# A change to a kernel

A Trainium2 kernel in raw Bass. Each change is traced through the code before it is run; then its result is given, and at the end why.

## The inputs

The reference program's inputs, by name, type and shape:

~~~text
x: float32 [6250, 256]
src: int32 [106250]
dst: int32 [106250]
node_type_24: int32 [6250]
L0_gnn_emb: float32 [24, 256]
L0_gnn_le_W1: float32 [1024, 512]
L0_gnn_le_b1: float32 [1024]
L0_gnn_ln_g: float32 [1024]
L0_gnn_ln_b: float32 [1024]
L0_gnn_le_W2: float32 [256, 1024]
L0_gnn_le_b2: float32 [256]
L0_gnn_W1: float32 [256, 256]
L0_gnn_al1: float32 [4, 64]
L0_gnn_ar1: float32 [4, 64]
L0_gnn_b1: float32 [256]
L0_gnn_W2: float32 [256, 256]
L0_gnn_al2: float32 [4, 64]
L0_gnn_ar2: float32 [4, 64]
L0_gnn_b2: float32 [256]
L0_ffn_W_fx: float32 [256, 512]
L0_ffn_b_fx: float32 [512]
L0_ffn_W_x: float32 [256, 512]
L0_ffn_b_x: float32 [512]
L0_ffn_W_slice: float32 [64, 64]
L0_ffn_b_slice: float32 [64]
L0_ffn_W_q: float32 [64, 64]
L0_ffn_W_k: float32 [64, 64]
L0_ffn_W_v: float32 [64, 64]
L0_ffn_W_out: float32 [512, 256]
L0_ffn_b_out: float32 [256]
L0_ffn_temperature: float32 [1, 8, 1, 1]
~~~

## The kernel

This version passes the check below. Parts that the changes do not touch are left out, as marked.

~~~python
from contextlib import ExitStack
import concourse.bass as bass
from concourse import mybir
ALU = mybir.AluOpType
ACT = mybir.ActivationFunctionType
AX = mybir.AxisListType
F32 = mybir.dt.float32
BF16 = mybir.dt.bfloat16
# ... lines 9 to 14 stand in the diff
CLASSES = 24
FF = 1024
NT = -(-N // P)
TAIL = N - (NT - 1) * P
TPB = 32
BP = TPB * HEADS
ET = 832
EP = ET * P
NB = ET // TPB
PAIRS = NB // 2
DUOS = TPB // 2
DUOS_HELD = 4
EPP = EP // P
ROW = D + 2 * HEADS
NW = NT * P + P
BIG = 1e30
LN_EPS = 1e-5
SLOPE = 0.2
# ... lines 33 to 38 stand in the diff
    def sem(self, name):
        return self.ctx.enter_context(self.nc.semaphore(name))
    def sb(self, name, shape, dt=F32):
        return self.ctx.enter_context(self.nc.sbuf_tensor(name, shape, dt))
def sems(nc, ctx, *names):
# ... lines 44 to 49 stand in the diff
    for j in range(-4, 1):
        step(j, j % 4)
    with eng.Fori(0, (NT - 5) // 4) as k:
# ... lines 53 to 56 left out
def by_four(eng, step):
    with eng.Fori(0, NT // 4) as k:
# ... lines 59 to 63 left out
def constants_and_weights(c):
    nc, d = c.nc, c.d
    with ExitStack() as ctx:
        def sb(name, shape, dt=F32):
            return ctx.enter_context(nc.sbuf_tensor(name, shape, dt))
# ... lines 69 to 71 left out
        table = sb("table", [96, FF])
# ... lines 73 to 95 left out
        (dst_in, src_in, seq_in, table_in, fold_in, late_in, attn_in, emb_in, pool_done, v_step, p_step, a_step,
         zeroed, equal) = sems(
# ... lines 98 to 102 left out
        PE = ["base", "lasts", "rel0", "rel4", "src0", "src4", "table", "attn1", "attn2",
              "fused0", "fused1", "fused2", "fused3", "fused4", "fused5", "fused6", "fused7", "bias1"]
# ... lines 105 to 107 left out
        def edges_of(t, n, eng, done):
            eng.dma_start(t[:, 0:WHOLE, :], d[n][0:WHOLE * P, :].rearrange("(g p) e -> p g e", p=P)).then_inc(done, 16)
            eng.dma_start(t[0:LEFT, WHOLE, :], d[n][WHOLE * P:ET, :]).then_inc(done, 16)
        with nc.Block(no_gpsimd_drain=True) as block:
            @block.sync
            def _(sp):
# ... lines 114 to 138 left out
            def _(act):
                edges_of(src_i, "src", act, src_in)
                act.wait_ge(pool_done, 2)
                with nc.allow_non_contiguous_dma(reason="short vectors"):
                    for i in range(2):
                        for j, a in enumerate(("al", "ar")):
                            for u in range(2):
                                to = attn[i][u * HID:(u + 1) * HID].rearrange("p k a -> p (k a)")
                                at = HEADS * j + u
# ... lines 148 to 150 left out
                    act.dma_start(seq[:], bass.AP(dst_at.tensor, dst_at.offset, [[EPP, P], [1, EPP + 1]])).then_inc(seq_in, 16)
# ... lines 152 to 154 left out
                A(c.base_bc[:, 512:ET], pm[3][:, 0:ET - 512], ACT.Copy).then_inc(a_step, 1)
                act.wait_ge(p_step, pe_at["lasts"])
                A(ends[:, 1:513], pm[4][0:HEADS, :], ACT.Copy)
                A(ends[:, 513:ET + 1], pm[5][0:HEADS, 0:ET - 512], ACT.Copy).then_inc(a_step, 1)
                act.wait_ge(p_step, pe_at["rel0"])
                A(c.rel[:, 0:512], pm[7][:], ACT.Copy).then_inc(a_step, 1)
                act.wait_ge(p_step, pe_at["rel4"])
                A(c.rel[:, 512:ET], pm[1][:, 0:ET - 512], ACT.Copy).then_inc(a_step, 1)
                for k in range(8):
                    act.wait_ge(p_step, pe_at[f"fused{k}"])
                    A(c.fused[:, k, :], pm[4 + k % 2][:, 0:ROW], ACT.Copy).then_inc(a_step, 1)
                act.wait_ge(p_step, pe_at["bias1"])
                A(c.bias1[:], pm[6][:, 0:ROW], ACT.Copy).then_inc(a_step, 1)
            @block.gpsimd
            def _(pool):
# ... lines 170 to 193 left out
            def _(dve):
# ... lines 195 to 246 left out
                for to, e in ((same[:, 0, :], 0), (c.single[:], 1)):
                    V.tensor_tensor(to, c.base_bc[0:HEADS, :], ends[:, e:e + ET], ALU.is_equal).then_inc(equal, 1)
# ... lines 249 to 270 left out
            def _(pe):
                M, T = nc.tensor.matmul, nc.tensor.transpose
# ... lines 273 to 275 left out
                for t, at, m in ((firsts, 2, P), (lasts, 4, HEADS)):
                    pe.wait_ge(v_step, v_at["firsts" if at == 2 else "lasts"])
# ... lines 278 to 281 left out
                for t, banks, after in ((rel_f, (7, 1), "rel"), (src_f, (6, 0), "src")):
                    pe.wait_ge(v_step, v_at[after])
                    for half in range(2):
                        for g in range(4 * half, min(7, 4 * half + 4)):
                            rows = min(P, ET - g * P)
# ... lines 287 to 317 left out
def encode(c):
    nc, d = c.nc, c.d
    with ExitStack() as ctx:
        def sb(name, shape, dt=F32):
            return ctx.enter_context(nc.sbuf_tensor(name, shape, dt))
# ... lines 323 to 329 left out
        fe = [sb(f"fe{i}", [P, ROW]) for i in range(2)]
# ... lines 331 to 334 left out
        rows = [sb(f"rows{i}", [P, P], I32) for i in range(2)]
# ... lines 336 to 342 left out
        in_ = sems(nc, ctx, "x_in0", "x_in1")
        stored = sems(nc, ctx, "fe_stored0", "fe_stored1")
        scattered = sems(nc, ctx, "er_scattered0", "er_scattered1")
        found = sems(nc, ctx, "rows_in0", "rows_in1")
        (chain, xn_ready, hot_ready, z_half, xT_done, xT_ready, z_done, var_x, std_x, var_z, std_z, scale_z, zn_ready,
         zT_done, yT_ready, fe_done, fe_ready, tile_ready, start_ready) = sems(
# ... lines 349 to 351 left out
        free_x, counted, zeroed = sems(nc, ctx, "free_x", "counted", "zeroed2")
        with nc.Block(no_gpsimd_drain=True) as block:
            @block.sync
            def _(sp):
                def store(j, q):
                    sp.wait_ge(fe_ready, j + 1)
                    sp.dma_start(d["table1"][bass.ds(j * P, P), :], fe[q][:]).then_inc(stored[q], 16)
                def load(j, q, n=P):
                    sp.wait_ge(free_x, j + 1)
                    sp.dma_start(x[q][0:n, :], d["x"][bass.ds(j * P, n), :]).then_inc(in_[q], 16)
                    at = d["labels"]
                    sp.dma_start(lab[q][:], at[bass.ds(j * P, P)].unsqueeze(0).broadcast_to([96, P])).then_inc(in_[q], 16)
# ... lines 364 to 368 left out
                for o in range(0, flat, 2048):
                    w = min(2048, flat - o)
                    sp.dma_start(v[:, o:o + w], c.acc[:, 0, 0:w]).then_inc(zeroed, 16)
# ... lines 372 to 385 left out
            def _(pool):
                def fetch(j, q):
                    pool.wait_ge(tile_ready, j + 1)
                    pool.nop(nofuse=True)
                    nc.gpsimd.indirect_dma_start(
                        out=rows[q][:], out_offset=None, in_=d["dst"],
                        in_offset=bass.IndirectOffsetOnAxis(ap=tile_i[q][:], axis=0)).then_inc(found[q], 16)
                def scatter(j, q, n=P):
                    pool.wait_ge(fe_ready, j + 1)
                    pool.wait_ge(start_ready, j + 1)
                    pool.nop(nofuse=True)
                    nc.gpsimd.indirect_dma_start(
                        out=d["er_start1"], out_offset=bass.IndirectOffsetOnAxis(ap=start_i[q][0:n, :], axis=0),
                        in_=fe[q][0:n, D + HEADS:ROW], in_offset=None).then_inc(scattered[q], 16)
# ... lines 400 to 410 left out
                for q in range(2):
                    pool.wait_ge(scattered[q], 16 * len(range(q, NT, 2)))
            @block.vector
            def _(dve):
                V = nc.vector
                def stats_x(j, q):
                    dve.wait_ge(in_[q], 16 * (2 * (j // 2) + 2) if isinstance(j, int) else (j + 2 - q) * 16)
# ... lines 418 to 454 left out
                def edge_start(j, q):
                    if not known_below(j, 2):
                        dve.wait_ge(scattered[q], (j - q) * 8)
                    dve.wait_ge(found[q], 16 * (j // 2 + 1) if isinstance(j, int) else (j + 2 - q) * 8)
# ... lines 459 to 466 left out
                def features(j, q):
                    if not known_below(j, 2):
                        dve.wait_ge(stored[q], (j - q) * 8)
                        dve.wait_ge(scattered[q], (j - q) * 8)
                    dve.wait_ge(fe_done, j + 1)
                    V.tensor_tensor(fe[q][:], p_fe[:, 0:ROW], c.bias1[:], ALU.add).then_inc(fe_ready, 1)
# ... lines 473 to 493 left out
            def _(act):
# ... lines 495 to 499 left out
                def copy_x(j, q):
                    act.wait_ge(xT_done, j + 1)
                    A(xnT[q][:], p_xT[:, 0:D], ACT.Copy).then_inc(xT_ready, 1)
# ... lines 503 to 534 left out
            def _(pe):
                M, T = nc.tensor.matmul, nc.tensor.transpose
# ... lines 537 to 557 left out
                def fe_mm(j, q):
                    pe.wait_ge(yT_ready, 2 * j + 2)
                    if not known_below(j, 1):
                        pe.wait_ge(fe_ready, j)
# ... lines 562 to 576 left out
                with pe.Fori(1, (NT - 3) // 2) as k:
                    tile(2 * k + 1, 1)
                    tile(2 * k + 2, 0)
                tile(NT - 2, 1, ahead=1)
                tile(NT - 1, 0, ahead=0)
# ... lines 582 to 595 stand in the diff
        def sb(name, shape, dt=F32):
            return ctx.enter_context(nc.sbuf_tensor(f"{name}_{layer}", shape, dt))
        def two(name, shape, dt=F32):
            return [sb(f"{name}{i}", shape, dt) for i in range(2)]
        rows = two("rows", [P, TPB, ROW])
        scaled = sb("scaled", [P, DUOS_HELD, 2, D])
        window = sb("window", [P, DUOS_HELD, 2, P])
        idx_now = two("idx_now", [P, TPB], I32)
        er = two("er_now", [BP, P])
        el = sb("el", [P, BP])
        dst_i = two("dst_i", [BP, P + 2], I32)
# ... lines 607 to 618 left out
        carried = sb("carried", [HEADS, NB * TPB + 1])
        sums = sb("sums", [HEADS, NB * TPB + 1])
# ... lines 621 to 626 left out
        fade_t = sb("fade_t", [BP, TPB])
        fades = two("fades", [P, 2, TPB])
        room = rows[1][:].rearrange("p t r -> p (t r)")
# ... lines 630 to 635 stand in the diff
        p_w = [ctx.enter_context(nc.psum_tensor(f"p_w{i}_{layer}", [P, 512], F32)) for i in range(2)]
        turned_e, e, run_max, node_max = (p_e[0:BP, i * P:(i + 1) * P] for i in range(4))
        run_sum, full_sum, prob, node_sum = turned_e, e, run_max, node_max
        p_fade = p_carry[:, 320:320 + 2 * TPB]
        wt = [p[:, 0:BP] for p in p_w]
        iota = [p[:, 256:256 + P] for p in p_w]
        (idx_ready, prep_by_dve, prep_by_pe, prep_by_act, scaled_ready, mm_done, copied, fixed, cleared) = sems(
            nc, ctx, *(f"{n}_{layer}" for n in ("idx_ready", "prep_by_dve", "prep_by_pe", "prep_by_act", "scaled_ready",
# ... lines 644 to 658 stand in the diff
            wxT = scaled[0:SD].rearrange("p a u n -> p (a u n)").rearrange("p (h n) -> p h n", h=SH)
            bx_w = window[0:SD].rearrange("p a u n -> p (a u) n")
            wsl = weight[0:SD, 0:SG]
# ... lines 662 to 665 left out
            slices_in, slice_v, slice_p = sems(nc, ctx, "slices_in", "slice_v", "slice_p")
# ... lines 667 to 671 left out
        PE_PREP = ["eT", "last", "bring", "ends", "bring_sum", "turn", "fades"]
# ... lines 673 to 676 left out
            return b * len(PE_PREP) + PE_PREP.index(name) + 1
        def by_act(b, name):
            return b * len(ACT_PREP) + ACT_PREP.index(name) + 1
# ... lines 680 to 685 stand in the diff
                def load(b, q):
                    if not known_below(b, 2):
                        sp.wait_ge(prep_by_dve, by_dve(b - 2, "e0"))
                    ee = d[f"er_edge{layer}"]
                    sp.dma_start(er[q][:], ee.rearrange("h (b t e) -> b t h e", t=TPB, e=P)[bass.ds(b, 1)].rearrange(
                        "b t h e -> (b t) h e")).then_inc(loaded[q], 16)
                    sp.dma_start(dst_i[q][:], d["dst_over"][bass.ds(b * TPB, TPB), :].unsqueeze(1).broadcast_to(
                        [TPB, HEADS, P + 2])).then_inc(loaded[q], 16)
                sp.dma_start(er_at, d[f"er_start{layer}"].rearrange("(p a) h -> p a h", p=P)).then_inc(moved, 16)
                if layer == 1:
# ... lines 696 to 704 left out
                                     (c.b_out[:], bcast_rows(d["b_out"], P, D))):
                            sp.dma_start(t, n).then_inc(slices_in, 16)
                for h in range(HEADS):
# ... lines 708 to 718 stand in the diff
                        sp.dma_start(d["table2"][j * P:(j + 1) * P, :], fe[j % HELD_FE][:]).then_inc(stored[j % HELD_FE], 16)
                    for r in range(HELD_FE):
                        sp.wait_ge(stored[r], 16 * len(range(r, NT, HELD_FE)))
            @block.gpsimd
            def _(pool):
                nc.gpsimd.indirect_dma_start(
                    out=first_row[:], out_offset=None, in_=d[f"table{layer}"],
                    in_offset=bass.IndirectOffsetOnAxis(ap=c.first_id[:], axis=0)).then_inc(row_in, 16)
                with pool.Fori(0, PAIRS) as k:
                    for q in range(2):
                        b = 2 * k + q
                        pool.wait_ge(idx_ready, b + 1)
# ... lines 731 to 736 stand in the diff
                                in_offset=bass.IndirectOffsetOnAxis(ap=idx_now[q][:, s:s + 1], axis=0)
                            ).then_inc(gathered[q], 16)
                if layer == 1:
# ... lines 740 to 761 stand in the diff
                    def after(name):
                        dve.wait_ge(slice_v, SLICE_V.index(name) + 1)
                    def turned(name):
# ... lines 765 to 789 left out
                def index(b, q):
                    V.tensor_copy(idx_now[q][:], c.idx[:, bass.ds(b * TPB, TPB)]).then_inc(idx_ready, 1)
                def prep(b, q):
# ... lines 793 to 818 left out
                    def last():
# ... lines 820 to 822 left out
                    def carries():
                        dve.wait_ge(prep_by_pe, by_pe(b, "last"))
# ... lines 825 to 831 left out
                    def own():
# ... lines 833 to 853 left out
                    def pass_sums():
                        dve.wait_ge(prep_by_pe, by_pe(b, "ends"))
                        V.tensor_tensor(passed[:], p_carry[0:HEADS, 128 + TPB:128 + 2 * TPB],
                                        c.single[:, bass.ds(b * TPB, TPB)], ALU.mult).then_inc(prep_by_dve, 1)
                    def carry_sums():
                        after("passed")
                        V.tensor_tensor_scan(sums[:, bass.ds(b * TPB + 1, TPB)], passed[:], p_carry[0:HEADS, 128:128 + TPB],
                                             sums[:, bass.ds(b * TPB, 1)], ALU.mult, ALU.add).then_inc(prep_by_dve, 1)
                    def bring_sums():
                        after("sums")
                        V.tensor_tensor(in_sum[:], p_carry[0:HEADS, 128 + TPB:128 + 2 * TPB],
                                        sums[:, bass.ds(b * TPB, TPB)], ALU.mult).then_inc(prep_by_dve, 1)
# ... lines 866 to 885 left out
                    return {0: [same_], 1: [cut_], 13: [add, leak], 14: [forth, back], 15: [last], 17: [carries, bring],
                            18: [own, full], 19: [shift], 21: [sum_forth], 22: [sum_back, ends_],
                            24: [pass_sums, carry_sums, bring_sums], 26: [own_sum, sum_full, guard],
                            27: [invert, weigh, fade]}
                def make_window(k, q, p, by):
                    dve.wait_ge(mm_done, 2 * k + 2)
                    V.tensor_tensor(window[:, slot(q, p)], iota[by].unsqueeze(1).broadcast_to([P, 2, P]),
                                    c.rel[:, bass.ds(2 * k, 2)].unsqueeze(2).broadcast_to([P, 2, P]), ALU.is_equal)
                def scale(q, p):
                    V.tensor_tensor(scaled[:, slot(q, p)].rearrange("p u (h f) -> p u h f", h=HEADS),
                                    rows[q][:, 2 * p:2 * p + 2, 0:D].rearrange("p u (h f) -> p u h f", h=HEADS),
                                    wt[q][:, 2 * HEADS * p:2 * HEADS * (p + 1)].rearrange("p (u h) -> p u h", h=HEADS).unsqueeze(
                                        3).broadcast_to([P, 2, HEADS, HID]), ALU.mult).then_inc(scaled_ready, 1)
                def fix(i, q, s, at):
                    dve.wait_ge(copied, i + RING + 1)
                    dve.wait_ge(fixed, i + RING)
                    for a in range(2):
                        col = c.acc[:, a, bass.ds(at, 1)]
                        o = V.scalar_tensor_tensor(out=col, in0=col, scalar=fades[q][:, a, s:s + 1],
                                                   in1=p_part[s % RING][:, a * P:a * P + 1], op0=ALU.mult, op1=ALU.add)
                    o.then_inc(fixed, 1)
                def bases(i, n):
                    return nc.values_load_multi_w_load_instructions(
                        c.base[0:1, bass.ds(i, n)], engines=DVE_ONLY, min_val=0, max_val=N,
                        skip_runtime_bounds_check_because="a node's number")[1]
# ... lines 911 to 917 stand in the diff
                        old = 2 * k - 2
                        if p == 0:
                            if not known_below(b, 1):
                                at = bases(old, 2)
                        elif p % 4 == 1:
                            at = bases(old, 8 if p + 4 <= DUOS else 2 * (DUOS - p))
                        to = (q, p + 1) if p + 1 < DUOS else (1 - q, 0)
                        of = (q, 2 * p - 2) if p > 0 else (1 - q, TPB - 2)
                        scales = ahead or p + 1 < DUOS
                        fixes = p > 0 or not known_below(b, 1)
                        u = 2 * ((p - 1) % 4) if p > 0 else 0
                        if scales:
                            make_window(k + 1, *to, q)
                        if fixes:
                            fix(old, *of, at[u])
                        for step in steps.get(2 * p, ()):
                            step()
                        if scales:
                            if p + 1 == DUOS:
                                dve.wait_ge(prep_by_act, by_act(b + 1, "fades"))
                            scale(*to)
                        if fixes:
# ... lines 940 to 954 stand in the diff
                dve.wait_ge(moved, 16)
                dve.wait_ge(row_in, 16)
                for h in range(HEADS):
# ... lines 958 to 960 left out
                if layer == 1:
                    V.memset(c.acc[:], 0.0).then_inc(cleared, 1)
# ... lines 963 to 968 left out
                dve.wait_ge(cleared, 5 if layer == 1 else 4)
                dve.sem_inc(fixed, RING)
# ... lines 971 to 982 left out
                with dve.Fori(1, PAIRS - 1) as k:
                    batch(2 * k, 0, True, more=True)
                    batch(2 * k + 1, 1, True, more=True)
                batch(NB - 2, 0, True)
                batch(NB - 1, 1, False)
            @block.scalar
            def _(act):
                A = nc.scalar.activation
                def rectify(m):
                    act.wait_ge(bias_in, 16 * 2)
                    act.wait_ge(fixed, min(ET, complete_after(4 * m + 3)) + RING)
                    o, w = NODE_CHUNKS[m]
# ... lines 995 to 1003 stand in the diff
                        act.wait_ge(prep_by_dve, by_dve(b, "down"))
                        A(alpha[:], full_max[:, 0:1], ACT.Exp, bias=carry[:], scale=-1.0)
                        A(prob, down[:], ACT.Exp).then_inc(prep_by_act, 1)
                    def copy_fades():
# ... lines 1008 to 1016 stand in the diff
                            at = nc.values_load_multi_w_load_instructions(
                                c.base[0:1, bass.ds(i, 8)], engines=ACT_ONLY, min_val=0, max_val=N,
                                skip_runtime_bounds_check_because="a node's number")[1]
                        act.wait_ge(mm_done, i + HELD + 1)
                        act.wait_ge(copied, i + RING)
                        A(c.acc[:, :, bass.ds(at[s % 8] + 1, P - 1)],
                          p_part[s % RING][:, 0:2 * P].rearrange("p (a n) -> p a n", a=2)[:, :, 1:P],
# ... lines 1024 to 1043 stand in the diff
                M, T = nc.tensor.matmul, nc.tensor.transpose
                def slice_weights():
                    pe.wait_ge(slices_in, 16 * 6)
                    for k in range(2):
                        for h in range(SH):
                            m = M(p_part[k][:, h * SG:(h + 1) * SG], wxT[:, h, k * P:(k + 1) * P], wsl, start=True, stop=True)
                        m.then_inc(slice_p, 1)
                    pe.wait_ge(slice_v, SLICE_V.index("ones") + 1)
                    for h in range(SH):
                        m = M(p_part[2][:, h * SG:(h + 1) * SG], bx_w[:, h, :], wsl, start=True, stop=True)
                    m.then_inc(slice_p, 1)
                    pe.wait_ge(slice_v, SLICE_V.index("wc1") + 1)
# ... lines 1056 to 1061 stand in the diff
                        pe.wait_ge(prep_by_act, by_act(NB - 1, "fades"))
                    else:
                        pe.wait_ge(fe_ready, j - 2)
                    for k in range(2):
                        m = M(p_fe[j % 3][:, 0:ROW], c.acc[:, k, j * P:(j + 1) * P], c.gext2[:, k, :], start=k == 0,
                              stop=k == 1)
                    m.then_inc(fe_done, 1)
                def prep(b, q):
                    def eT():
                        pe.wait_ge(prep_by_act, by_act(b, "el"))
                        pe.nop(nofuse=True)
                        T(turned_e, el[:], c.ident[:]).then_inc(prep_by_pe, 1)
                    def last():
                        pe.wait_ge(prep_by_dve, by_dve(b, "last_max"))
                        pe.nop(nofuse=True)
                        M(p_carry[0:HEADS, 0:TPB], c.is_head[:], last_max[:], start=True,
                          stop=True).then_inc(prep_by_pe, 1)
                    def bring():
                        pe.wait_ge(prep_by_dve, by_dve(b, "brought"))
                        pe.nop(nofuse=True)
                        M(p_carry[0:BP, 64:64 + TPB], c.head_parts[:], brought[:], start=True,
                          stop=True).then_inc(prep_by_pe, 1)
                    def ends_():
                        pe.wait_ge(prep_by_dve, by_dve(b, "ends"))
                        pe.nop(nofuse=True)
                        M(p_carry[0:HEADS, 128:128 + 2 * TPB], c.is_head[:], ends[:].rearrange("p a t -> p (a t)"),
                          start=True, stop=True).then_inc(prep_by_pe, 1)
                    def bring_sum():
                        pe.wait_ge(prep_by_dve, by_dve(b, "in_sum"))
                        pe.nop(nofuse=True)
                        M(p_carry[0:BP, 256:256 + TPB], c.head_parts[:], in_sum[:], start=True,
                          stop=True).then_inc(prep_by_pe, 1)
                    def turn():
                        pe.wait_ge(prep_by_dve, by_dve(b, "weight"))
                        pe.nop(nofuse=True)
                        T(wt[q], weight[:], c.ident[:]).then_inc(prep_by_pe, 1)
                    def fades_():
                        pe.wait_ge(prep_by_dve, by_dve(b, "fade"))
                        pe.nop(nofuse=True)
                        for a in range(2):
                            m = M(p_fade[:, a * TPB:(a + 1) * TPB], c.to_rows[:, a, :], fade_t[:], start=True, stop=True)
                        m.then_inc(prep_by_pe, 1)
                    return {13: eT, 15: last, 17: bring, 22: ends_, 24: bring_sum, 27: turn, 28: fades_}
                def batch(b, q, ahead):
                    steps = prep(b + 1, 1 - q) if ahead else {}
                    for s in range(TPB):
                        i = b * TPB + s
                        if s % 2 == 0:
                            pe.wait_ge(scaled_ready, b * DUOS + s // 2 + 1 + 2 * DUOS)
                        pe.wait_ge(copied, i + 1)
                        pe.wait_ge(fixed, i + 1)
                        at = slot(q, s // 2)
                        for a in range(2):
                            m = M(p_part[s % RING][:, a * P:(a + 1) * P], scaled[:, at, s % 2, a * P:(a + 1) * P],
                                  window[:, at, s % 2, :], start=True, stop=True)
# ... lines 1117 to 1124 stand in the diff
                if layer == 2:
                    slice_weights()
                for _, step in sorted(prep(0, 0).items()):
                    step()
                with pe.Fori(0, PAIRS - 1) as k:
                    batch(2 * k, 0, True)
                    batch(2 * k + 1, 1, True)
# ... lines 1132 to 1138 stand in the diff
XM = 2 * GROUP
def slice_sums(c, swT, std, tables, p_sum, bank):
    nc, d = c.nc, c.d
    with ExitStack() as ctx:
        def sb(name, shape):
            return ctx.enter_context(nc.sbuf_tensor(name, shape, F32))
# ... lines 1145 to 1160 left out
        x_in = sems(nc, ctx, *(f"jx_in{i}" for i in range(4)))
        x2_out = sems(nc, ctx, *(f"x2_out{i}" for i in range(XM)))
        (h_ready, h_turned, x2_ready, stat, var_ready, std_ready, rstd_ready, x2_turned, x2T_ready, l_done, logit_ready,
         top_ready, low_ready, ex_ready, total_ready, inv_ready, scale_ready, sw_ready, sum_done, sw_turned, swT_ready) = sems(
# ... lines 1165 to 1177 left out
        with nc.Block(no_gpsimd_drain=True) as block:
            @block.sync
            def _(sp):
                def load(j):
                    n = TAIL if j == NT - 1 else P
                    if j >= 4:
                        sp.wait_ge(x2_ready, j - 3)
                    sp.dma_start(x[j % 4][0:n, :], d["x"][j * P:j * P + n, :]).then_inc(x_in[j % 4], 16)
# ... lines 1186 to 1200 left out
            def _(dve):
# ... lines 1202 to 1248 left out
            def _(pool):
# ... lines 1250 to 1268 left out
            def _(act):
                A = nc.scalar.activation
                def rectify(b):
# ... lines 1272 to 1274 left out
                    i.then_inc(h_ready, 1)
# ... lines 1276 to 1281 left out
                def copy_x(j):
# ... lines 1283 to 1286 left out
                    A(x2T[q][:].rearrange("p k n -> p (k n)"), p_xT[:, 0:D], ACT.Copy).then_inc(x2T_ready, 1)
                def keep(j):
                    act.wait_ge(sw_turned, j + 1)
                    A(swT[:, :, j * P:(j + 1) * P], p_t[:].rearrange("p (k n) -> p k n", k=4),
                      ACT.Copy).then_inc(swT_ready, 1)
# ... lines 1292 to 1308 left out
            def _(pe):
                M, T = nc.tensor.matmul, nc.tensor.transpose
                def turn_h(j):
                    pe.wait_ge(h_ready, j // 4 + 1)
# ... lines 1313 to 1353 left out
class SliceTables:
    def __init__(self, nc, ctx, acc):
# ... lines 1356 to 1360 left out
        (self.in_room,) = sems(nc, ctx, "slice_tables_in")
    def load(self, sp, d):
        for k in range(2):
            sp.dma_start(self.wfx[:, k, :], d["W_fx"][k * P:(k + 1) * P, :]).then_inc(self.in_room, 16)
        sp.dma_start(self.bfx, d["b_fx"].unsqueeze(0)).then_inc(self.in_room, 16)
        for t, n in ((self.wq, "W_q"), (self.wk, "W_k"), (self.wv, "W_v")):
            sp.dma_start(t, d[n]).then_inc(self.in_room, 16)
        sp.dma_start(self.wo, d["W_out"].rearrange("(s p) n -> p s n", p=P)).then_inc(self.in_room, 16)
def slice_block(c):
    nc, d = c.nc, c.d
    with ExitStack() as ctx:
# ... lines 1372 to 1374 left out
        bank = [ctx.enter_context(nc.psum_tensor(f"bank{i}", [P, 512], F32)) for i in range(4)]
# ... lines 1376 to 1378 left out
def attention_and_output(c, swT, std, tables, p_sum, bank):
    nc, d = c.nc, c.d
    with ExitStack() as ctx:
        def sb(name, shape, dt=F32):
            return ctx.enter_context(nc.sbuf_tensor(name, shape, dt))
# ... lines 1384 to 1403 left out
        v_step, p_step, a_step, cleared, xb_ready, y_done, y_ready = sems(
            nc, ctx, "a_v", "a_p", "a_a", "a_cleared", "xb_ready", "y_done", "y_ready")
        loaded = sems(nc, ctx, *(f"x2_in{i}" for i in range(4)))
        stored = sems(nc, ctx, "y_stored0", "y_stored1")
# ... lines 1408 to 1411 left out
        PE = ["qkT", "qk", "share", "meanT", "tokT_a", "tokT_b", "uT_a", "uT_b", "lg_a", "lg_b", "v", "exT_a", "exT_b",
              "oT_a", "oT_b", "vp0", "vp1", "vp2", "vp3"]
# ... lines 1414 to 1421 left out
        at = [slice(h * SG, (h + 1) * SG) for h in range(SH)]
# ... lines 1423 to 1431 left out
        with nc.Block(no_gpsimd_drain=True) as block:
            @block.gpsimd
            def _(pool):
# ... lines 1435 to 1442 left out
            def _(dve):
# ... lines 1444 to 1501 left out
            def _(act):
# ... lines 1503 to 1538 left out
            def _(pe):
                M, T = nc.tensor.matmul, nc.tensor.transpose
# ... lines 1541 to 1626 left out
            def _(sp):
                def load(j):
                    if j >= 4:
                        sp.wait_ge(xb_ready, j - 3)
                    sp.dma_start(x2[j % 4][:], d["x2"][j * P:(j + 1) * P, :]).then_inc(loaded[j % 4], 16)
# ... lines 1632 to 1653 left out
        c.acc = c.sb("acc", [P, 2, NW])
# ... lines 1655 to 1670 left out
            c.gext2 = c.sb("gext2", [P, 2, ROW])
# ... lines 1672 to 1691 left out
def kernel(**inputs):
# ... lines 1693 to 1696 left out
    src, dst = np.asarray(inputs["src"]), np.asarray(inputs["dst"])
# ... lines 1698 to 1714 left out
    dram = {n[3:]: nc.dram_tensor(n, a.shape, mybir.dt.from_np(a.dtype), kind="ExternalInput").ap()
            for n, a in arrays.items()}
    for i in (1, 2):
        dram[f"table{i}"] = nc.dram_tensor(f"table{i}", [NT * P, ROW], F32, kind="Internal").ap()
        dram[f"er_start{i}"] = nc.dram_tensor(f"er_start{i}", [EP, HEADS], F32, kind="Internal").ap()
        dram[f"er_edge{i}"] = nc.dram_tensor(f"er_edge{i}", [HEADS, EP], F32, kind="Internal").ap()
    dram["weight_sums"] = nc.dram_tensor("weight_sums", [HEADS, NT * P], F32, kind="Internal").ap()
    dram["x2"] = nc.dram_tensor("x2_rows", [NT * P, D], F32, kind="Internal").ap()
    dram["out"] = nc.dram_tensor("out_0", [N, D], F32, kind="ExternalOutput").ap()
    build(nc, dram)
    return run_bass_kernel_spmd(nc, [arrays], core_ids=[0]).results[0]["out_0"]
~~~

## The check

Each version is built for the chip and then run in the instruction-level simulator with its race detector on. The run must end, and the outputs must be finite and agree with the reference within bounds. A version can fail by a data race, a semaphore race, a deadlock, NaN or inf, wrong values, a read of memory that it has not written, or a refusal by the build. The simulator fills memory that was never written with NaN and refuses most reads of bytes that still belong to an earlier tile.

## Change 1, to the kernel above

~~~diff
--- before.py
+++ after.py
@@ -9,6 +9,7 @@
 I32 = mybir.dt.int32
 DVE_ONLY = (mybir.EngineType.DVE,)
 ACT_ONLY = (mybir.EngineType.Activation,)
+SP_ONLY = (mybir.EngineType.SP,)
 P = 128
 N, E, D = 6250, 106250, 256
 HEADS, HID = 4, 64
@@ -33,6 +34,8 @@
 RING = 4
 SH, SD, SG = 8, 64, 64
 INNER = SH * SD
+OWN_BY_SP = 96
+OWN_BY_ACT = P - OWN_BY_SP
 class Core:
     def __init__(self, nc, ctx, dram):
         self.nc, self.ctx, self.d = nc, ctx, dram
@@ -44,6 +47,8 @@
     return [ctx.enter_context(nc.semaphore(n)) for n in names]
 def known_below(j, n):
     return isinstance(j, int) and j < n
+def known(j, n):
+    return isinstance(j, int) and j == n
 def a_tile(j):
     return not isinstance(j, int) or 0 <= j < NT
 def staggered(eng, step):
@@ -582,14 +587,17 @@
 NODE_CHUNKS = [(o, min(512, NT * P - o)) for o in range(0, NT * P, 512)]
 def complete_after(j):
     return -(-(E - N + P * (j + 1)) // P)
+LAST_TWO = ET - 2 * TPB
+ER_SLOTS = 16
 RECTIFIED_AT = {}
 for _m in range(len(NODE_CHUNKS)):
-    _s = max(0, complete_after(4 * _m + 3) + 3 - (ET - TPB))
-    RECTIFIED_AT.setdefault(min(_s, TPB), []).append(_m)
-FEATURES_AT = {t: [] for t in range(TPB + 1)}
+    RECTIFIED_AT.setdefault(min(max(0, complete_after(4 * _m + 3) + 3 - LAST_TWO), 2 * TPB), []).append(_m)
+ER_AT = {t: [] for t in range(2 * TPB + 1)}
+FEATURES_AT = {t: [] for t in range(2 * TPB + 1)}
 for _j in range(NT):
-    _s = max(max(0, complete_after(4 * (_j // 4) + 3) + 4 - (ET - TPB)), 1 + 5 * _j // 7)
-    FEATURES_AT[min(_s, TPB)].append(_j)
+    _s = complete_after(4 * (_j // 4) + 3) + 4 + _j % 4 // 2 - LAST_TWO
+    ER_AT[min(_s, 2 * TPB)].append(_j)
+    FEATURES_AT[min(max(_s, TPB + 1 + 5 * _j // 7), 2 * TPB)].append(_j)
 def edges(c, layer):
     nc, d = c.nc, c.d
     with ExitStack() as ctx:
@@ -630,6 +638,9 @@
         er_at = room[:, 0:EPP * HEADS].rearrange("p (a h) -> p a h", h=HEADS)
         spread = room[:, EPP * HEADS:2 * EPP * HEADS].rearrange("p (h a) -> p h a", h=HEADS)
         first_row = sb("first_row", [P, ROW])
+        own_rows = sb("own_rows", [P, ROW])
+        own_src = sb("own_src", [1, P], I32)
+        act_src = sb("act_src", [1, PAIRS * OWN_BY_ACT], I32)
         p_part = [ctx.enter_context(nc.psum_tensor(f"p_part{i}_{layer}", [P, 512], F32)) for i in range(RING)]
         p_e = ctx.enter_context(nc.psum_tensor(f"p_e_{layer}", [P, 512], F32))
         p_carry = ctx.enter_context(nc.psum_tensor(f"p_carry_{layer}", [P, 512], F32))
@@ -644,15 +655,22 @@
                                                 "mm_done", "copied", "fixed", "cleared")))
         moved, row_in, scanned = sems(nc, ctx, *(f"{n}_{layer}" for n in ("er_moved", "row_in", "scanned")))
         gathered = sems(nc, ctx, *(f"gathered{i}_{layer}" for i in range(2)))
+        own_named, act_named, own_in, own_placed = sems(
+            nc, ctx, *(f"{n}_{layer}" for n in ("own_named", "act_named", "own_in", "own_placed")))
         loaded = sems(nc, ctx, *(f"batch_in{i}_{layer}" for i in range(2)))
         HELD_FE = 6
         if layer == 1:
             fe = [sb(f"fe_next{i}", [P, ROW]) for i in range(HELD_FE)]
             start_i = sb("start_next", [P, NT], I32)
             p_fe = [p_e, p_carry, p_w[0]]
+            er_next = sb("er_next", [P, NT, 2 * HEADS])
+            p_er = [p_carry[:, 384 + 2 * HEADS * i:384 + 2 * HEADS * (i + 1)] for i in range(ER_SLOTS)]
+            er_done, er_ready = sems(nc, ctx, "er2_done", "er2_ready")
+            def step_of(b, s):
+                return (b - NB + 2) * TPB + s if isinstance(b, int) and b >= NB - 2 else None
             h_ready, start_ready, fe_done, fe_ready = sems(nc, ctx, "h_ready", "start2_ready", "fe2_done", "fe2_ready")
             stored = sems(nc, ctx, *(f"fe2_stored{i}" for i in range(HELD_FE)))
-            scattered = sems(nc, ctx, *(f"er2_scattered{i}" for i in range(HELD_FE)))
+            (scattered,) = sems(nc, ctx, "er2_scattered")
         if layer == 1:
             (bias_in,) = sems(nc, ctx, "bias_in")
         else:
@@ -680,6 +698,7 @@
         def slot(q, p):
             return (q * DUOS + p) % DUOS_HELD
         HELD = 2 * DUOS_HELD
+        BY_POOL = (TPB, TPB - 1)
         with nc.Block(no_gpsimd_drain=True) as block:
             @block.sync
             def _(sp):
@@ -708,11 +727,37 @@
                     sp.wait_ge(scanned, h + 1)
                     sp.dma_start(d[f"er_edge{layer}"][h].rearrange("(p a) -> p a", p=P), spread[:, h, :]).then_inc(moved, 16)
                 sp.wait_ge(moved, 16 * (1 + HEADS))
+                def name_own(k):
+                    sp.dma_start(own_src[:], d["src"][bass.ds(2 * TPB * k + TPB, 1), :]).then_inc(own_named, 16)
+                def load_own(k, last=False):
+                    sp.wait_ge(own_named, 16 * k + 16)
+                    if not known_below(k, 1):
+                        sp.wait_ge(own_placed, k)
+                    sp.nop(nofuse=True)
+                    for o in range(0, OWN_BY_SP, 8):
+                        at = nc.values_load_multi_w_load_instructions(
+                            own_src[0:1, o:o + 8], engines=SP_ONLY, min_val=0, max_val=N - 1,
+                            skip_runtime_bounds_check_because="a node's number")[1]
+                        for r in range(8):
+                            sp.dma_start(own_rows[o + r:o + r + 1, :],
+                                         d[f"table{layer}"][bass.ds(at[r], 1), :]).then_inc(own_in, 16)
+                    if not last:
+                        name_own(k + 1)
+                name_own(0)
+                named = d["src"]
+                sp.dma_start(act_src[:].rearrange("o (k r) -> o k r", r=OWN_BY_ACT),
+                             bass.AP(named.tensor, named.offset + TPB * P + OWN_BY_SP,
+                                     [[0, 1], [2 * TPB * P, PAIRS], [1, OWN_BY_ACT]])).then_inc(act_named, 16)
                 load(0, 0)
                 load(1, 1)
-                with sp.Fori(1, PAIRS) as k:
+                load_own(0)
+                with sp.Fori(1, PAIRS - 1) as k:
                     load(2 * k, 0)
                     load(2 * k + 1, 1)
+                    load_own(k)
+                load(NB - 2, 0)
+                load(NB - 1, 1)
+                load_own(PAIRS - 1, last=True)
                 if layer == 1:
                     for j in range(NT):
                         sp.wait_ge(fe_ready, j + 1)
@@ -731,6 +776,8 @@
                         for s in range(TPB):
                             if s % 4 == 0:
                                 pool.wait_ge(scaled_ready, b * DUOS + s // 2 + 2)
+                            if s < TPB - BY_POOL[q]:
+                                continue
                             pool.nop(nofuse=True)
                             nc.gpsimd.indirect_dma_start(
                                 out=rows[q][:, s, :], out_offset=None, in_=d[f"table{layer}"],
@@ -740,22 +787,23 @@
                     pool.wait_ge(start_ready, 1)
                     for j in range(NT):
                         n = TAIL if j == NT - 1 else P
-                        pool.wait_ge(fe_ready, j + 1)
+                        pool.wait_ge(er_ready, j + 1)
                         pool.nop(nofuse=True)
                         nc.gpsimd.indirect_dma_start(
                             out=d["er_start2"], out_offset=bass.IndirectOffsetOnAxis(ap=start_i[0:n, j:j + 1], axis=0),
-                            in_=fe[j % HELD_FE][0:n, D + HEADS:ROW], in_offset=None).then_inc(scattered[j % HELD_FE], 16)
-                    for r in range(HELD_FE):
-                        pool.wait_ge(scattered[r], 16 * len(range(r, NT, HELD_FE)))
+                            in_=er_next[0:n, j, HEADS:2 * HEADS], in_offset=None).then_inc(scattered, 16)
+                    pool.wait_ge(scattered, 16 * NT)
             @block.vector
             def _(dve):
                 V = nc.vector
                 def features(j):
                     if j >= HELD_FE:
                         dve.wait_ge(stored[j % HELD_FE], 16 * (j // HELD_FE))
-                        dve.wait_ge(scattered[j % HELD_FE], 16 * (j // HELD_FE))
                     dve.wait_ge(fe_done, j + 1)
                     V.tensor_copy(fe[j % HELD_FE][:], p_fe[j % 3][:, 0:ROW]).then_inc(fe_ready, 1)
+                def right_terms(j):
+                    dve.wait_ge(er_done, j + 1)
+                    V.tensor_copy(er_next[:, j, :], p_er[j % ER_SLOTS]).then_inc(er_ready, 1)
                 def slice_weights():
                     def step(ins):
                         ins.then_inc(slice_v, 1)
@@ -911,7 +959,7 @@
                 def batch(b, q, ahead, more=False):
                     steps = prep(b + 1, 1 - q) if ahead else {}
                     if more:
-                        dve.wait_ge(gathered[q], (b + 2 - q) * 8 * TPB)
+                        dve.wait_ge(gathered[q], (b + 2 - q) * 8 * BY_POOL[q])
                         index(b + 2, q)
                     for p in range(DUOS):
                         k = b * DUOS + p
@@ -940,15 +988,21 @@
                             fix(old + 1, of[0], of[1] + 1, at[u + 1])
                         for step in steps.get(2 * p + 1, ()):
                             step()
-                        if layer == 1 and not ahead:
-                            for j in FEATURES_AT.get(2 * p - 2, []) + FEATURES_AT.get(2 * p - 1, []):
+                        t = step_of(b, 2 * p - 2) if layer == 1 else None
+                        if t is not None:
+                            for j in ER_AT.get(t, []) + ER_AT.get(t + 1, []):
+                                right_terms(j)
+                            for j in FEATURES_AT.get(t, []) + FEATURES_AT.get(t + 1, []):
                                 features(j)
                     if not ahead:
                         at = bases(ET - 2, 2)
                         fix(ET - 2, q, TPB - 2, at[0])
                         fix(ET - 1, q, TPB - 1, at[1])
                         if layer == 1:
-                            for t in range(TPB - 2, TPB + 1):
+                            for t in range(2 * TPB - 2, 2 * TPB + 1):
+                                for j in ER_AT[t]:
+                                    right_terms(j)
+                            for t in range(2 * TPB - 2, 2 * TPB + 1):
                                 for j in FEATURES_AT[t]:
                                     features(j)
                 index(0, 0)
@@ -995,9 +1049,15 @@
                     for a in range(2):
                         i = A(c.acc[:, a, o:o + w], c.acc[:, a, o:o + w], ACT.Relu, bias=c.gat_b[:, 0, a:a + 1])
                     i.then_inc(h_ready, 1)
-                def prep(b, q):
+                def prep(b, q, k):
+                    def place():
+                        act.wait_ge(own_in, 16 * P * k + 16 * P)
+                        act.wait_ge(scaled_ready, b * DUOS + 1)
+                        A(rows[1][:, 0, :], own_rows[:], ACT.Copy).then_inc(own_placed, 1)
                     def pick():
-                        act.wait_ge(gathered[q], (b + 2 - q) * 8 * TPB)
+                        act.wait_ge(gathered[q], (b + 2 - q) * 8 * BY_POOL[q])
+                        if q == 1:
+                            act.wait_ge(own_placed, k + 1)
                         A(el[:].rearrange("p (t h) -> p t h", h=HEADS), rows[q][:, :, D:D + HEADS],
                           ACT.Copy).then_inc(prep_by_act, 1)
                     def probs():
@@ -1008,9 +1068,22 @@
                         act.wait_ge(prep_by_pe, by_pe(b, "fades"))
                         A(fades[q][:].rearrange("p a t -> p (a t)"), p_fade,
                           ACT.Copy).then_inc(prep_by_act, 1)
-                    return {12: pick, 19: probs, 29: copy_fades}
-                def batch(b, q, ahead):
-                    steps = prep(b + 1, 1 - q) if ahead else {}
+                    steps = {12: pick, 19: probs, 29: copy_fades}
+                    if q == 1:
+                        steps[11] = place
+                    return steps
+                def own_numbers(k, o):
+                    return nc.values_load_multi_w_load_instructions(
+                        act_src[0:1, bass.ds(OWN_BY_ACT * k + o, 8)], engines=ACT_ONLY, min_val=0, max_val=N - 1,
+                        skip_runtime_bounds_check_because="a node's number")[1]
+                def load_own(r, node):
+                    act.dma_start(own_rows[OWN_BY_SP + r:OWN_BY_SP + r + 1, :],
+                                  d[f"table{layer}"][bass.ds(node, 1), :]).then_inc(own_in, 16)
+                OWN_AT = ([s for s in range(13, 29, 2)], [s for s in range(TPB) if s % 4 != 3])
+                def batch(k, q, ahead):
+                    b = 2 * k + q
+                    steps = prep(b + 1, 1 - q, k + q) if ahead else {}
+                    own = {} if known_below(k, PAIRS) else {s: i + 8 * q for i, s in enumerate(OWN_AT[q])}
                     for s in range(TPB):
                         i = b * TPB + s
                         if s % 8 == 0:
@@ -1024,20 +1097,33 @@
                           ACT.Copy).then_inc(copied, 1)
                         if s in steps:
                             steps[s]()
-                        if layer == 1 and not ahead:
-                            for m in RECTIFIED_AT.get(s, ()):
+                        if s in own:
+                            r = own[s]
+                            if r == 0:
+                                act.wait_ge(own_placed, k + 1)
+                            if r % 8 == 0:
+                                nodes = own_numbers(k + 1, r)
+                            load_own(r, nodes[r % 8])
+                        if layer == 1 and step_of(b, s) is not None:
+                            for m in RECTIFIED_AT.get(step_of(b, s), ()):
                                 rectify(m)
                 act.sem_inc(copied, RING)
+                act.wait_ge(act_named, 16)
+                act.nop(nofuse=True)
+                for r in range(OWN_BY_ACT):
+                    if r % 8 == 0:
+                        nodes = own_numbers(0, r)
+                    load_own(r, nodes[r % 8])
                 act.wait_ge(cleared, 5 if layer == 1 else 4)
-                for _, step in sorted(prep(0, 0).items()):
+                for _, step in sorted(prep(0, 0, 0).items()):
                     step()
                 with act.Fori(0, PAIRS - 1) as k:
-                    batch(2 * k, 0, True)
-                    batch(2 * k + 1, 1, True)
-                batch(NB - 2, 0, True)
-                batch(NB - 1, 1, False)
+                    batch(k, 0, True)
+                    batch(k, 1, True)
+                batch(PAIRS - 1, 0, True)
+                batch(PAIRS - 1, 1, False)
                 if layer == 1:
-                    for m in RECTIFIED_AT[TPB]:
+                    for m in RECTIFIED_AT.get(2 * TPB, ()):
                         rectify(m)
             @block.tensor
             def _(pe):
@@ -1056,6 +1142,14 @@
                     for k in range(2):
                         m = M(p_part[3][:], ones[:], c.wc[:, k, :], start=k == 0, stop=k == 1)
                     m.then_inc(slice_p, 1)
+                def right_terms(j):
+                    pe.wait_ge(h_ready, j // 4 + 1)
+                    if j >= ER_SLOTS:
+                        pe.wait_ge(er_ready, j - ER_SLOTS + 1)
+                    for k in range(2):
+                        m = M(p_er[j % ER_SLOTS], c.acc[:, k, j * P:(j + 1) * P], c.gext2[:, k, D:ROW], start=k == 0,
+                              stop=k == 1)
+                    m.then_inc(er_done, 1)
                 def features(j):
                     pe.wait_ge(h_ready, j // 4 + 1)
                     if j < 3:
@@ -1117,8 +1211,10 @@
                         m.then_inc(mm_done, 1)
                         if s in steps:
                             steps[s]()
-                        if layer == 1 and not ahead:
-                            for j in FEATURES_AT.get(s, ()):
+                        if layer == 1 and step_of(b, s) is not None:
+                            for j in ER_AT.get(step_of(b, s), ()):
+                                right_terms(j)
+                            for j in FEATURES_AT.get(step_of(b, s), ()):
                                 features(j)
                 pe.sem_inc(mm_done, HELD)
                 pe.sem_inc(scaled_ready, 2 * DUOS)
@@ -1132,7 +1228,9 @@
                 batch(NB - 2, 0, True)
                 batch(NB - 1, 1, False)
                 if layer == 1:
-                    for j in FEATURES_AT[TPB]:
+                    for j in ER_AT[2 * TPB]:
+                        right_terms(j)
+                    for j in FEATURES_AT[2 * TPB]:
                         features(j)
 GROUP = 7
 LEAD = 10
~~~

### Trace

1. The diff, in its order.
- Constants: `SP_ONLY`, `OWN_BY_SP = 96`, `OWN_BY_ACT = 32`; `known` is added.
- `RECTIFIED_AT`, `ER_AT` and `FEATURES_AT` now span the last two batches, t = 0..64.
- SBUF: `own_rows`, `own_src`, `act_src`, `er_next`. PSUM: `p_er`, 16 slots of 8 columns in `p_carry` from column 384.
- Semaphores: `own_named`, `act_named`, `own_in`, `own_placed`, `er_done`, `er_ready`; one `scattered`.
- SP names and loads rows 0..95 of tile 0 of each odd batch; ACT loads rows 96..127 and places all 128 into `rows[1][:, 0, :]`.
- Pool skips s = 0 of odd batches; `gathered[1]` counts 31 per batch; the scatter reads `er_next`.
- DVE, ACT and PE gain `right_terms`, `place`, `own_numbers` and `load_own`, and new places for features.

2. Constants. ET = 832, NB = 26, PAIRS = 13, NT = 49, DUOS = 16. The odd batch of pair k starts at tile 64k+32. `bass.ds(2 * TPB * k + TPB, 1)` names it, and the `act_src` pattern starts at element 32·128+96 with stride 64·128 and 13 trips. The last is tile 800, in range.

3. Pool counts. For b = 1, `(b + 2 - q) * 8 * BY_POOL[q]` is 2·8·31 = 496 = 16·31. For b = 25 it is 26·8·31 = 6448 = 13·496. Even batches keep 32. `if s < TPB - BY_POOL[q]` skips only s = 0, after the wait at s % 4 == 0. These agree.

4. Are all 128 rows loaded? SP has 12 groups of 8. ACT has 8 steps at q = 0 (13..27) and 24 at q = 1, so r runs 0..31. Pair 0 comes from the prologue, and pairs 1..12 from the `Fori` with k = 0..11. `place` waits `16 * P * k + 16 * P`, the full total through pair k, so mixed completion order cannot satisfy it early. SP's loads for pair k wait `own_placed` ≥ k; ACT's loads for k+1 wait `own_placed` ≥ k+1. The reuse of `own_rows` closes there.

5. Is `rows[1][:, 0, :]` free when placed? `act.wait_ge(scaled_ready, b * DUOS + 1)` with PE's initial 32 means duo 0 of batch b-2 was scaled. For b = 1 the bytes were `room`. SP issues its 96 loads only after `sp.wait_ge(moved, 16 * (1 + HEADS))`, so the stores from `spread` landed first. `pick` waits `own_placed` ≥ k+1 before reading, and DVE's scale of the next batch's duo 0 waits for "fades", which follows. Closed.

6. `own_src`: SP waits `own_named` 16k+16, loads registers, and only then issues `name_own(k + 1)`. The loop 1..11 names up to 12, and the last call names nothing more. `act_src` is written once and awaited by `act_named`. Both have one partition and are read at int32 offsets. Closed.

7. `er_next[:, j, :]` has one slot per j, so dropping the `scattered` waits from DVE removes no needed order. The scatter waits `er_ready` j+1 and reads columns 4..7, which are the last 4 of `D:ROW`. The total is 16·49. Closed.

8. Step times. `complete_after(j)` = ceil(781.25 + j + 1) = 783 + j. For j = 0: 786+4-768 = 22. Group g gives ER times 22+4g (two tiles) and 23+4g (two tiles). Group 9: 58, 58, 59, 59. Group 10 (j = 40..43): 62, 62, 63, 63. j = 44..48 are clamped to 64. `FEATURES_AT` takes the maximum with 33 + 5j//7: j = 39 gives 60, j = 40 gives max(62, 61) = 62, j = 41 gives 62, j = 42 and 43 give 63, and 44..48 give 64.

9. First trip. PE at t = 22 (tile 790) waits `h_ready` 1. ACT rectifies chunk 0 at t = 21, waiting `fixed` 790, so fixes through 785. DVE reaches fix 785 at p = 9 of batch 24, before any `right_terms`. No cycle here.

10. Do `p_er` writes share a bank with live data? `p_carry` columns 0..383 hold the prep results, and 384..511 are free, so no bytes overlap. Each group's two matmuls are consecutive, so cleared bits hurt no other open group. But at s = 22 PE runs `ends_`, then `right_terms(0)` and `(1)`. DVE's `pass_sums` waits only for "ends" and reads `p_carry` while those writes may run. Likewise, DVE copies slot j while PE writes slot j+1, held back only by `er_ready, j - ER_SLOTS + 1`. The Trainium skill's PSUM page says two engines on one bank and quadrant at once collide even at disjoint columns. This is a real hazard, dependent on timing and on how the detector treats columns.

11. Can the interleaving of ER and features lock? PE's order is ER(t), F(t), ER(t+1), F(t+1). DVE's order is ER(t), ER(t+1), F(t), F(t+1). PE's `features(j)` waits `fe_ready` ≥ j-2, so DVE must have copied features through j-3. In a middle pair such as t = 60, 61, a step has at most two features, so for an F(t) tile, j-3 lies in an earlier pair. That closes for middle pairs, whose ER(t+1) needs PE past F(t) only.

12. The tail differs. DVE's last loop trip p = 15 has t = 32+28 = 60 and covers 60 and 61, so features through j = 39 are copied and `fe_ready` = 40. Then `for t in range(2 * TPB - 2, 2 * TPB + 1): for j in ER_AT[t]: right_terms(j)` runs j = 40..48 completely before the loop calling `features(40)`.

13. PE at s = 30: ER 40, 41; F40 waits 38, F41 waits 39, both met. At s = 31: matmul 831, ER 42, 43; F42 waits 40, met. F43 waits `fe_ready` ≥ 41, which needs DVE's `features(40)`. ER 44..48 are issued by PE only after the batch, in `for j in ER_AT[2 * TPB]`.

14. DVE copies ER 40..43, then `right_terms(44)` waits `er_done` ≥ 45. PE has supplied 44 and stands in F43. DVE reaches `features(40)` only after `right_terms(48)`. PE waits for DVE and DVE waits for PE. Does another increment help? `fe_ready` comes only from DVE's features and `er_done` only from PE's `right_terms`. Nothing breaks the cycle, whatever the timing.

15. Weighing. The own-row path closes. The bank sharing of step 10 comes earlier in time but is only possible, as its columns are disjoint. The cycle of steps 12 to 14 is certain on every schedule: PE in `features(43)`, DVE in `right_terms(44)`, at the end of layer 1. The forecast is a deadlock, with a reported PSUM bank conflict as the alternative.

Verdict before the run: it deadlocks (chance of passing: 3 in 100).

### Result

The version failed with a data race.

~~~text
PsumBankConflict: PSUM bank conflict (core 0): DVE READ(p_carry_1) and the earlier PE WRITE(p_carry_1) both use PSUM bank 5, partitions 0-31, and nothing orders them: the earlier instruction is PE instruction #3022 and engine DVE is only synchronized with PE instructions through #3012.
Prior Instruction I-11690 :  PE Matmult out=[dt.float32@p_carry_1_set+408:[[512, 128], [1, 8]]] in=[dt.float32@gext2_set+520:[[528, 128], [1, 8]], dt.float32@acc_set+6784:[[12800, 128], [1, 128]]] start_tensor_calc=False stop_tensor_calc=True tile_size=(128, 128) tile_position=(0, 0)  update:S[er2_done]++1
Current Instruction I-7748 : DVE TensorTensor wait:S[prep_by_pe_1]>=179 out=[dt.float32@passed_1_set:[[32, 4], [1, 32]]] in=[dt.float32@p_carry_1_set+160:[[512, 4], [1, 32]], dt.float32@single_set+800:[[832, 4], [1, 32]]] op=AluOpType.mult  update:S[prep_by_dve_1]++1
~~~

## Trying a fix

Step 10 found it: `pass_sums` of batch 25 (179 = 25·7+4, "ends") reads column 160 while `right_terms(3)` writes column 408, slot 3, both in bank 5. Features through `p_carry` share the slip. One repair is a bank outside live use, group handshakes, and step 14's cycle broken.

~~~diff
--- before.py
+++ after.py
@@ -597,5 +597,5 @@
 for _j in range(NT):
     _s = complete_after(4 * (_j // 4) + 3) + 4 + _j % 4 // 2 - LAST_TWO
-    ER_AT[min(_s, 2 * TPB)].append(_j)
+    ER_AT[min(max(_s, TPB + 1), 2 * TPB)].append(_j)
     FEATURES_AT[min(max(_s, TPB + 1 + 5 * _j // 7), 2 * TPB)].append(_j)
 def edges(c, layer):
@@ -663,5 +663,5 @@
             fe = [sb(f"fe_next{i}", [P, ROW]) for i in range(HELD_FE)]
             start_i = sb("start_next", [P, NT], I32)
-            p_fe = [p_e, p_carry, p_w[0]]
+            p_fe = [p_e, p_w[0]]
             er_next = sb("er_next", [P, NT, 2 * HEADS])
             p_er = [p_carry[:, 384 + 2 * HEADS * i:384 + 2 * HEADS * (i + 1)] for i in range(ER_SLOTS)]
@@ -801,7 +801,7 @@
                         dve.wait_ge(stored[j % HELD_FE], 16 * (j // HELD_FE))
                     dve.wait_ge(fe_done, j + 1)
-                    V.tensor_copy(fe[j % HELD_FE][:], p_fe[j % 3][:, 0:ROW]).then_inc(fe_ready, 1)
+                    V.tensor_copy(fe[j % HELD_FE][:], p_fe[j % 2][:, 0:ROW]).then_inc(fe_ready, 1)
                 def right_terms(j):
-                    dve.wait_ge(er_done, j + 1)
+                    dve.wait_ge(er_done, min(4 * (j // 4) + 4, NT))
                     V.tensor_copy(er_next[:, j, :], p_er[j % ER_SLOTS]).then_inc(er_ready, 1)
                 def slice_weights():
@@ -1000,10 +1000,11 @@
                         fix(ET - 1, q, TPB - 1, at[1])
                         if layer == 1:
-                            for t in range(2 * TPB - 2, 2 * TPB + 1):
-                                for j in ER_AT[t]:
-                                    right_terms(j)
-                            for t in range(2 * TPB - 2, 2 * TPB + 1):
-                                for j in FEATURES_AT[t]:
-                                    features(j)
+                            for ts in ((2 * TPB - 2, 2 * TPB - 1), (2 * TPB,)):
+                                for t in ts:
+                                    for j in ER_AT[t]:
+                                        right_terms(j)
+                                for t in ts:
+                                    for j in FEATURES_AT[t]:
+                                        features(j)
                 index(0, 0)
                 dve.wait_ge(moved, 16)
@@ -1145,6 +1146,8 @@
                 def right_terms(j):
                     pe.wait_ge(h_ready, j // 4 + 1)
-                    if j >= ER_SLOTS:
-                        pe.wait_ge(er_ready, j - ER_SLOTS + 1)
+                    if j < 4:
+                        pe.wait_ge(prep_by_act, by_act(NB - 1, "fades"))
+                    else:
+                        pe.wait_ge(er_ready, 4 * (j // 4))
                     for k in range(2):
                         m = M(p_er[j % ER_SLOTS], c.acc[:, k, j * P:(j + 1) * P], c.gext2[:, k, D:ROW], start=k == 0,
@@ -1153,10 +1156,10 @@
                 def features(j):
                     pe.wait_ge(h_ready, j // 4 + 1)
-                    if j < 3:
+                    if j < 2:
                         pe.wait_ge(prep_by_act, by_act(NB - 1, "fades"))
                     else:
-                        pe.wait_ge(fe_ready, j - 2)
+                        pe.wait_ge(fe_ready, j - 1)
                     for k in range(2):
-                        m = M(p_fe[j % 3][:, 0:ROW], c.acc[:, k, j * P:(j + 1) * P], c.gext2[:, k, :], start=k == 0,
+                        m = M(p_fe[j % 2][:, 0:ROW], c.acc[:, k, j * P:(j + 1) * P], c.gext2[:, k, :], start=k == 0,
                               stop=k == 1)
                     m.then_inc(fe_done, 1)
~~~

Right terms now start at t = 33, after the last "fades", and own `p_carry`; groups of four alternate between PE writes and DVE copies. Features rotate over the other two banks. PE can wait only for copies that DVE reaches without PE's later work, and the split tail lets `features(40)` precede `right_terms(44)`. The main risks are a tail order missed in left-out lines and a layer 2 fault that the stop concealed. Chance of passing: 80 in 100.

The patched version passed the check.

The run bears out the patch as a whole, which was not run on a chip; no hunk was tested alone, and the tail's cycle was never reported by a run. It cures the fault with order that reaches every printed access to the shared bank; that the accesses of the left-out prep steps also end before the last "fades" rests on the passed check. It gives up right terms for tiles 0 to 11 during batch 24 and the third feature bank. Of the 16 slots in `p_er`, at most four are now live together.

## Why change 1 failed

The rule is one of bank and quadrant, not of columns: the Trainium skill's page "PSUM — Partial Sum Buffer" reports that a TensorE write and a VectorE read of one bank and quadrant at once collide even at disjoint columns, and that colliding reads mostly return wrong data, so on a chip `passed` could get wrong values.

Before the change, features ran only when `not ahead`, and PE's first ones waited for `by_act(NB - 1, "fades")`. By then no prep step was left to read `p_carry`.

The trace in hindsight. Step 10 found this pair of accesses and cited the bank and quadrant rule, but step 15 called the fault "only possible, as its columns are disjoint". `dve.wait_ge(prep_by_pe, by_pe(b, "ends"))` holds DVE only behind the "ends" matmul, and no wait in PE's `right_terms` for tiles 0 to 3 holds PE back until `pass_sums` has read. The absence of order was thus certain from the code, and it is met in batch 24, before the tail. Tiles 0 and 1, which step 10 named, lack the same order; the message names j = 3, at step 23.

The cycle of steps 12 to 14 recounts correctly, but it was not run, since the check stopped first. The patched version does not have it: PE's `features(43)` now waits for `fe_ready` 42, and DVE copies features 40 and 41 before it waits in `right_terms(44)`.

To carry over. When new matmuls go into spare columns of a PSUM bank already in use, list every other engine's access to that bank in the quadrants that they write and require waits that order each pair, directly or through other waits, since disjoint columns give no protection. Rank an unordered pair met early above a deadlock met later.
